# A change to a kernel

A Trainium2 kernel in raw Bass. Each change is traced through the code before it is run; then its result is given, and at the end why.

## The inputs

From the reference program:

~~~python
kernel_name = 'mk_xattn_ffn_d1_seqx_r4_2b3bef'
~~~

The reference program's inputs, by name, type and shape:

~~~text
x: float32 [8, 512, 512]
ctx_2048: float32 [8, 1601, 512]
L0_xattn_wq: float32 [512, 512]
L0_xattn_bq: float32 [512]
L0_xattn_wkv: float32 [1024, 512]
L0_xattn_bkv: float32 [1024]
L0_xattn_wp: float32 [512, 512]
L0_xattn_bp: float32 [512]
L0_ffn_w_gate: float32 [512, 8]
L0_ffn_wi_0: float32 [8, 512, 256]
L0_ffn_wi_1: float32 [8, 512, 256]
L0_ffn_wo: float32 [8, 256, 512]
~~~

## The kernel

This version passes the check below. Parts that the changes do not touch are left out, as marked.

~~~python
import itertools
from contextlib import ExitStack, contextmanager
import concourse.bass as bass
from concourse import mybir
F32 = mybir.dt.float32
F16 = mybir.dt.float16
BF16 = mybir.dt.bfloat16
I32 = mybir.dt.int32
U32 = mybir.dt.uint32
ALU = mybir.AluOpType
ACT = mybir.ActivationFunctionType
AX = mybir.AxisListType
P = 128
B, N, C = 8, 512, 512
M = 1601
H, DH = 16, 32
E, TOPK, FF = 8, 2, 256
# ... lines 18 to 24 left out
WSCALE = 64.0
# ... lines 26 to 29 left out
def phase(nc):
    with ExitStack() as held:
        sems = []
        def sem(name):
            sems.append(held.enter_context(nc.semaphore(name)))
            return sems[-1]
        with nc.Block() as block:
            yield block, sem
        for s in sems:
            nc.gpsimd.sem_clear(s)
        nc.all_engine_barrier()
class Steps:
    def __init__(self, eng, sem):
        self.eng, self.sem, self.n = eng, sem, 0
# ... lines 44 to 47 left out
def sbuf(nc, held, name, shape, dt):
    return held.enter_context(nc.sbuf_tensor(name, shape, dt))
def banks(nc, held, names, dt=F32):
    n = 512 if dt == F32 else 1024
    return [held.enter_context(nc.psum_tensor(x, [P, n], dt)) for x in names]
# ... lines 53 to 62 left out
        def _(pool):
            pool.memset(k["ones"][:, :], 1.0).then_inc(filled, 1)
            pool.wait_ge(filled, 1)
            pool.affine_select(out=k["id32"][:, :], in_=k["ones"][:, :], compare_op=ALU.is_equal, fill=0.0,
                               base=0, pattern=[[-1, P]], channel_multiplier=1).then_inc(cut, 1)
        @block.vector
        def _(dve):
            dve.wait_ge(cut, 1)
            dve.tensor_copy(k["id16"][:, :], k["id32"][:, :])
            dve.tensor_copy(k["idb"][:, :], k["id32"][:, :])
    return k
def quantize_weight(nc, k, tag, w, w_t, s_row=None, s_col=None):
    with ExitStack() as held, phase(nc) as (block, sem):
# ... lines 76 to 84 left out
        loaded, step, quantized, spread, turned, rowed = (
            sem(x) for x in ("w_loaded", "w_step", "w_quantized", "w_spread", "w_turned", "w_rowed"))
        @block.sync
        def _(sp):
            sp.dma_start(w_n[:, :, :], w.rearrange("(t p) c -> p t c", p=P)).then_inc(loaded, 16)
# ... lines 90 to 113 left out
        def _(pe):
            pe.wait_ge(spread, 1)
            for t in range(CC):
                last = pe.matmul(ps_s[:, t * P:(t + 1) * P], k["ones"][:, :], diag[:, t, :], start=True, stop=True)
            last.then_inc(rowed, 1)
            pe.wait_ge(quantized, 1)
            for half in range(2):
                for c in range(2 * half, 2 * half + 2):
                    for t in range(CC):
                        at = (c % 2) * C + t * P
                        last = pe.transpose(ps_t[half][:, at:at + P], w_q[:, t, c * P:(c + 1) * P], k["idb"][:, :])
                last.then_inc(turned, 1)
def split_kv_weight(nc, wkv_t, wkv):
    with ExitStack() as held, phase(nc) as (block, sem):
        raw = sbuf(nc, held, "kv_raw", [P, CC, 2 * C], F32)
        loaded, high = sem("kv_loaded"), sem("kv_high")
        @block.sync
        def _(sp):
            for c in range(CC):
                sp.dma_start(raw[:, c, :], wkv_t[c * P:(c + 1) * P, :]).then_inc(loaded, 16)
        @block.vector
        def _(dve):
            dve.wait_ge(loaded, 16 * CC)
            for c in range(CC):
                dve.tensor_scalar(wkv[:, 0, c, :], raw[:, c, :], WSCALE, None, ALU.mult).then_inc(high, 1)
            for c in range(CC):
                dve.wait_ge(high, c + 1)
                dve.scalar_tensor_tensor(out=wkv[:, 1, c, :], in0=raw[:, c, :], scalar=WSCALE,
                                         in1=wkv[:, 0, c, :], op0=ALU.mult, op1=ALU.subtract)
# ... lines 143 to 145 left out
    done(dve.scalar_tensor_tensor(out=tmp, in0=var, scalar=EPS, in1=tmp, op0=ALU.add, op1=ALU.mult))
    done(dve.tensor_scalar(tmp, tmp, -0.5, 1.5, ALU.mult, ALU.add))
    done(dve.tensor_tensor(rstd, rstd, tmp, ALU.mult))
ROUNDS = 4
# ... lines 150 to 165 left out
TT = B * N // P
TILES = 72
# ... lines 168 to 173 left out
    kind, _, r = job
# ... lines 175 to 193 left out
        self.table = {}
# ... lines 195 to 288 left out
def attention_pass(nc, k, t):
    plan = Plan()
    with phase(nc) as (block, sem):
# ... lines 292 to 305 left out
        xn_out = [sem(f"a_xn_out{n}") for n in range(2)]
# ... lines 307 to 320 left out
        def context_low(eng, b, n):
# ... lines 322 to 325 left out
            eng.tensor_tensor(t["ctx"][:, 1, c, a:e], t["ctx_raw"][p % NRAW][:, 0:e - a], t["ctx"][:, 0, c, a:e],
                              ALU.subtract).then_inc(ctx_split, 1)
        @block.sync
        def _(sp):
# ... lines 330 to 353 left out
            for s in range(FIRST, END):
                for b, _ in plan.at("q_load", s):
# ... lines 356 to 358 left out
                    sp.dma_start(t["xm"][:, :, :],
                                 t["x"][b * N:(b + 1) * N, :].rearrange("(t p) c -> p t c", p=P)).then_inc(q_in, 16)
# ... lines 361 to 371 left out
                for b, _ in plan.at("sx_load", s):
# ... lines 373 to 375 left out
                    sp.dma_start(t["sx_row"][:, :],
                                 t["sx"][b * N:(b + 1) * N][None, :].to_broadcast([P, N])).then_inc(sx_in, 16)
                for b, kb in plan.at("q_store", s):
# ... lines 379 to 382 left out
                    sp.dma_start(t["q_full"][kb, :, b * N:(b + 1) * N], t["xm"][:, kb, :]).then_inc(q_out[i % 2], 16)
# ... lines 384 to 388 left out
                for b, m in plan.at("x2_store", s):
                    sp.wait_ge(x2_ready, b * QT + m + 1)
                    sp.dma_start(token_rows(t["x2"], b, m), t["o_full"][b % 2][:, m, :]).then_inc(x2_out[m], 16)
                for b, m in plan.at("xn_store", s):
# ... lines 393 to 399 stand in the diff
        def _(pe):
            def do_scores(s):
                v, j, g = s // SLOTS, s % SLOTS // GROUPS, s % GROUPS
# ... lines 403 to 540 left out
        def _(act):
            def exponentials(s):
# ... lines 543 to 548 left out
                act.activation(t["p"][s % NP][0:r, 0:len(tiles) * N], t["ps_s"][s % 2][0:r, 0:len(tiles) * N],
                               ACT.Exp, scale=float(DH) ** -0.5 / WSCALE).then_inc(shifted, 1)
# ... lines 551 to 573 left out
            def context_high(b, n):
# ... lines 575 to 580 left out
                act.copy(t["ctx"][:, 0, c, a:e], t["ctx_raw"][p % NRAW][:, 0:e - a]).then_inc(ctx_high, 1)
            for s in range(FIRST, END):
# ... lines 583 to 603 left out
                for b, m in plan.at("q_turned", s):
# ... lines 605 to 608 left out
                    act.copy(t["xq_t"][:, :, m * P:(m + 1) * P],
                             bank(job)[:, :].bitcast(BF16)[:, 0:C].rearrange("p (c n) -> p c n", c=CC)).then_inc(freed(job), 1)
# ... lines 611 to 624 left out
                for b, m in plan.at("turned", s):
# ... lines 626 to 630 left out
                    act.copy(t["oq_t"][:, :, :],
                             bank(job)[:, :].bitcast(BF16)[:, 0:C].rearrange("p (c n) -> p c n", c=CC)).then_inc(freed(job), 1)
# ... lines 633 to 637 left out
                for b, m in plan.at("high", s):
                    i = b * QT + m
                    act.wait_ge(centred, i + 1)
                    if i >= 2:
                        act.wait_ge(xn_out[i % 2], 16 * (i // 2))
# ... lines 643 to 645 left out
                for b, m in plan.at("xn_copy", s):
# ... lines 647 to 649 left out
                    if i >= 2:
                        wait_matmuls(act, ("gate", (i - 2) // QT, (i - 2) % QT))
                    act.copy(t["xn_t"][i % 2][:, :, :, :].rearrange("p s c n -> p (s c n)"),
                             bank(job)[:, :].bitcast(F16)).then_inc(freed(job), 1)
        @block.vector
        def _(dve):
            done = Steps(dve, dve_step)
            def low_probabilities(s):
# ... lines 658 to 662 left out
                high = full.bitcast(BF16).rearrange("p (n two) -> p n two", two=2)[:, :, 1]
# ... lines 664 to 775 left out
                    dve.scalar_tensor_tensor(out=t["xn_parts"][i % 2][:, 1, :], in0=t["o_full"][b % 2][:, m, :],
                                             scalar=t["rstd"][:, m:m + 1], in1=t["xn_parts"][i % 2][:, 0, :],
                                             op0=ALU.mult, op1=ALU.subtract).then_inc(xn_low, 1)
# ... lines 779 to 847 left out
        sb = lambda name, shape, dt=F32: sbuf(nc, held, "a_" + name, shape, dt)
# ... lines 849 to 861 left out
        t["xn_parts"] = [sb(f"xn_parts{n}", [P, 2, C], F16) for n in range(2)]
# ... lines 863 to 874 left out
def judge_range(nc, k, t):
    with ExitStack() as held, phase(nc) as (block, sem):
        sb = lambda name, shape: sbuf(nc, held, "j_" + name, shape, F32)
# ... lines 878 to 898 left out
        def _(pe):
            pe.wait_ge(ready, 1)
            pe.matmul(ps[0:1, 0:1], fit[:, :], k["ones"][:, 0:1], start=True, stop=True).then_inc(summed, 1)
def attention_with_maximum(nc, k, t):
    ROUNDS = [range(0, 8), range(8, KT)]
    with ExitStack() as held:
        sb = lambda name, shape: sbuf(nc, held, "g_" + name, shape, F32)
# ... lines 906 to 920 left out
        with nc.Fori(0, B) as b, nc.Fori(0, NBLK) as kb, phase(nc) as (block, sem):
# ... lines 922 to 929 left out
            def _(sp):
                sp.dma_start(ctx[:, :, :], t["ctx_t"][bass.ds(b, 1), :, :].rearrange("a (c p) n -> p (a c) n", p=P)).then_inc(loaded, 16)
                for n in range(2):
                    sp.dma_start(w[:, n, :, :], t["wkv_t"][:, bass.ds(kb * P + n * C, P)].rearrange("(c p) f -> p c f", p=P)).then_inc(loaded, 16)
                with nc.allow_non_contiguous_dma(reason="one bias for each partition"):
                    sp.dma_start(bk[:, :], t["bkv"][bass.ds(kb * P, P)].rearrange("(p a) -> p a", a=1)).then_inc(loaded, 16)
                sp.dma_start(bv[:, :], t["bkv"][bass.ds(kb * P + C, P)][None, :].to_broadcast([P, P])).then_inc(loaded, 16)
                with nc.allow_non_contiguous_dma(reason="one bias for each partition"):
                    sp.dma_start(bq[:, :], t["bq_in"][bass.ds(kb * P, P)].rearrange("(p a) -> p a", a=1)).then_inc(loaded, 16)
                sp.dma_start(q_t[:, :], t["q_full"][bass.ds(kb, 1), :, bass.ds(b * N, N)].rearrange("a p n -> (a p) n")).then_inc(loaded, 16)
                sp.wait_ge(biased, 1)
                sp.dma_start(t["o"][bass.ds(b * N, N), bass.ds(kb * P, P)].rearrange("(t p) c -> p t c", p=P), out[:, :, :]).then_inc(stored, 16)
                sp.wait_ge(stored, 16)
# ... lines 943 to 985 left out
            def _(act):
                for i in range(len(STEPS)):
                    act.wait_ge(topped, i + 1)
                    if i > 0:
                        act.wait_ge(turned, 2 * i)
                        act.wait_ge(normed, i)
                    act.activation(prob[:, :], ps_s[:, 0:M], ACT.Exp, bias=top[:, 0:1], scale=scale,
                                   accum_out=total[:, 0:1]).then_inc(raised, 1)
# ... lines 994 to 1031 left out
def project_outputs(nc, k, t):
    with ExitStack() as held:
        sb = lambda name, shape, dt=F32: sbuf(nc, held, "u_" + name, shape, dt)
        o, xin, x2 = ([sb(f"{x}{n}", [P, QT, C]) for n in range(2)] for x in ("o", "xin", "x2"))
        oy, y, xn = sb("oy", [P, QT, C]), sb("y", [P, QT, C]), sb("xn", [P, QT, C])
        oq = [sb(f"oq{n}", [P, QT, C], BF16) for n in range(2)]
        oqt = sb("oqt", [P, CC, N], BF16)
        parts = [sb(f"parts{n}", [P, QT, 2, C], F16) for n in range(2)]
# ... lines 1040 to 1048 left out
        with nc.Fori(0, B // ROUNDS) as i, phase(nc) as (block, sem):
# ... lines 1050 to 1054 left out
            o_in, x_in, x2_out, xn_out = (
                [sem(f"u_{x}{n}") for n in range(2)] for x in ("o_in", "x_in", "x2_out", "xn_out"))
            @block.sync
            def _(sp):
                rows = lambda a, n: a[bass.ds(i * (ROUNDS * N) + n * N, N), :].rearrange("(t p) c -> p t c", p=P)
                def load(n):
# ... lines 1061 to 1063 left out
                    sp.dma_start(o[n % 2][:, :, :], rows(t["o"], n)).then_inc(o_in[n % 2], 16)
                    sp.dma_start(xin[n % 2][:, :, :], rows(t["x"], n)).then_inc(x_in[n % 2], 16)
                load(0)
                load(1)
                for n in range(ROUNDS):
                    sp.wait_ge(x2_ready, QT * (n + 1))
                    sp.dma_start(rows(t["x2"], n), x2[n % 2][:, :, :]).then_inc(x2_out[n % 2], 16)
                    if n + 2 < ROUNDS:
# ... lines 1072 to 1078 stand in the diff
            @block.gpsimd
            def _(pool):
                def add_bias(n):
                    pool.wait_ge(x_in[n % 2], 16 * (n // 2 + 1))
                    pool.tensor_tensor(xin[n % 2][:, :, :], xin[n % 2][:, :, :],
                                       t["bp_row"][:, None, :].to_broadcast([P, QT, C]), ALU.add).then_inc(biased, 1)
                add_bias(0)
                for n in range(ROUNDS):
# ... lines 1087 to 1096 left out
                    pool.wait_ge(high, n + 1)
                    pool.tensor_tensor(parts[n % 2][:, :, 1, :], xn[:, :, :], parts[n % 2][:, :, 0, :],
                                       ALU.subtract).then_inc(split, 1)
            @block.scalar
            def _(act):
# ... lines 1102 to 1107 left out
                for n in range(ROUNDS):
# ... lines 1109 to 1113 left out
                    if n >= 1:
                        act.wait_ge(split, n)
# ... lines 1116 to 1120 left out
                    if n >= 2:
                        act.wait_ge(xn_out[n % 2], 16 * (n // 2))
                    act.copy(parts[n % 2][:, :, 0, :], xn[:, :, :]).then_inc(high, 1)
                    for g in range(4):
                        act.wait_ge(xn_turned, 4 * n + g + 1)
                        if n >= 1 and g == 0:
                            act.wait_ge(gated, n)
# ... lines 1128 to 1130 left out
            def _(dve):
                done = Steps(dve, step)
                def quantize(n):
# ... lines 1134 to 1143 left out
                    dve.tensor_scalar(oq[n % 2][:, :, :], o[n % 2][:, :, :], ROUND, None, ALU.subtract).then_inc(quantized, 1)
                def read_logits(n):
                    dve.wait_ge(gated, n + 1)
# ... lines 1147 to 1177 left out
            def _(pe):
# ... lines 1179 to 1198 left out
                for n in range(ROUNDS):
                    if n + 1 < ROUNDS:
                        project(n + 1)
                    for g in range(4):
                        if g == 0:
                            pe.wait_ge(high, n + 1)
                        if g == 2:
                            pe.wait_ge(split, n + 1)
# ... lines 1207 to 1217 left out
                    for m in range(QT):
                        for part in range(2):
                            for c in range(CC):
                                last = pe.matmul(ps_g[:, m * 2 * E:(m + 1) * 2 * E],
                                                 parts_t[:, part, c, m * P:(m + 1) * P], t["gate"][:, c, :],
# ... lines 1223 to 1228 stand in the diff
        raw = [sbuf(nc, held, f"e_raw{n}", [P, 2, 2 * FF], F32) for n in range(PIECES)]
        loaded = [sem(f"e_loaded{n}") for n in range(PIECES)]
        high, split = sem("e_high"), sem("e_split")
        def weight_piece(e, n, part):
            return t["wi"][:, e, part, 2 * n:2 * n + 2, :] if n < 2 else t["wo"][:, e, part, :, :]
        sb = lambda name, shape, dt=F32: sbuf(nc, held, "r_" + name, shape, dt)
        best = sb("best", [P, TT, 8])
        index = sb("index", [P, TT, 8], U32)
        chosen = sb("chosen", [P, TOPK, TT])
# ... lines 1238 to 1242 left out
        gap, ratio, first = (sb(n, [P, TT]) for n in ("gap", "ratio", "first"))
        pos, where_f, where, within_f, within = (
            sb("pos", [P, TOPK, TT]), sb("where_f", [P, TOPK, TT]), sb("where", [P, TOPK, TT], F16),
            sb("within_f", [P, TOPK, TT]), sb("within", [P, TOPK, TT], F16))
        w_high = sb("w_high", [P, TOPK, TT], F16)
        w_low = sb("w_low", [P, TOPK, TT], F16)
# ... lines 1249 to 1260 stand in the diff
        tile_i = sb("tile_i", [1, TILES], I32)
        tile_f = sb("tile_f", [1, TILES])
        passed = sb("passed", [1, TILES, E])
        of_tile = sb("of_tile", [1, TILES])
        before = sb("before", [P, P])
        before_b = sb("before_b", [P, P], BF16)
        ones_b = sb("ones_b", [P, P], BF16)
        ps_before, ps_total, ps_table = banks(nc, held, ["r_pb", "r_pt", "r_ps"])
        made, spread, step, hot_ready, summed, gap_ready, ratio_ready, tile_ready, listed = (
            sem("r_" + n) for n in ("made", "spread", "step", "hot_ready", "summed", "gap_ready", "ratio_ready",
                                    "tile_ready", "listed"))
        marked = [sem(f"r_marked{c}") for c in range(TOPK)]
        @block.gpsimd
        def _(pool):
            pool.iota(experts_i[:, :], [[1, E]], base=0, channel_multiplier=0)
            pool.iota(tile_i[:, :], [[1, TILES]], base=0, channel_multiplier=0)
            pool.iota(lane_i[:, :, :], [[1, P]], base=0, channel_multiplier=0)
            pool.iota(number_i[:, :, :], [[1, TILES]], base=0, channel_multiplier=0)
            pool.iota(block_i[:, :], [[1, TT]], base=0, channel_multiplier=0)
            pool.iota(row_i[:, :], [[1, 1]], base=1, channel_multiplier=1)
            pool.affine_select(out=before[:, :], in_=k["ones"][:, :], compare_op=ALU.is_gt, fill=0.0, base=0,
                               pattern=[[1, P]], channel_multiplier=-1).then_inc(made, 1)
        @block.sync
        def _(sp):
            for e in range(E):
                for n in range(PIECES):
                    if e >= 1:
                        sp.wait_ge(split, PIECES * (e - 1) + n + 1)
                    for h in range(2):
                        if n < 2:
                            sp.dma_start(raw[n][:, :, h * FF:(h + 1) * FF],
                                         (t["wi_0"], t["wi_1"])[h][e, n * 2 * P:(n + 1) * 2 * P, :]
                                         .rearrange("(c p) f -> p c f", p=P)).then_inc(loaded[n], 16)
                        else:
                            sp.dma_start(raw[n][:, h, :], t["w_out"][e, h * P:(h + 1) * P, :]).then_inc(loaded[n], 16)
        @block.scalar
        def _(act):
            def high_pieces(experts):
                for e in experts:
                    for n in range(PIECES):
# ... lines 1301 to 1314 stand in the diff
        def _(pe):
            pe.wait_ge(hot_ready, 1)
            flat = any_hot_b[:, :, :].rearrange("p t e -> p (t e)")
            pe.matmul(ps_before[:, 0:TT * E], before_b[:, :], flat, start=True, stop=True)
            pe.matmul(ps_total[:, 0:TT * E], ones_b[:, :], flat, start=True, stop=True).then_inc(summed, 1)
# ... lines 1320 to 1326 stand in the diff
        @block.vector
        def _(dve):
            done = Steps(dve, step)
            pieces = iter([(e, n) for e in range(E) for n in range(PIECES)])
            def low_pieces(count):
                flat = lambda a: a.rearrange("p a b -> p (a b)")
                for e, n in itertools.islice(pieces, count):
                    dve.wait_ge(high, PIECES * e + n + 1)
                    dve.scalar_tensor_tensor(out=flat(weight_piece(e, n, 1)), in0=flat(raw[n][:, :, :]),
                                             scalar=WSCALE, in1=flat(weight_piece(e, n, 0)), op0=ALU.mult,
                                             op1=ALU.subtract).then_inc(split, 1)
# ... lines 1338 to 1343 left out
            dve.tensor_tensor(gap[:, :], best[:, :, 1], best[:, :, 0], ALU.subtract).then_inc(gap_ready, 1)
# ... lines 1345 to 1379 left out
            done(dve.tensor_tensor(starts[:, :], e_src[:, :], tiles[:, :], ALU.subtract))
            done(dve.tensor_scalar(base[:, :], starts[:, :], float(P), None, ALU.mult))
            done(dve.tensor_tensor(place[:, :, :], src[:, :, :], total[:, :, :], ALU.subtract))
            done(dve.tensor_tensor(place[:, :, :], place[:, :, :], base[:, None, :].to_broadcast([P, TT, E]), ALU.add))
            done(dve.tensor_tensor(flat(place), flat(place), ps_before[:, 0:TT * E], ALU.add))
            low_pieces(2)
            for c in range(TOPK):
# ... lines 1387 to 1393 stand in the diff
            dve.tensor_copy(where[:, :, :], where_f[:, :, :])
            done(dve.scalar_tensor_tensor(out=within_f[:, :, :], in0=where_f[:, :, :], scalar=float(-P), in1=pos[:, :, :],
                                          op0=ALU.mult, op1=ALU.add))
            dve.tensor_copy(within[:, :, :], within_f[:, :, :])
            dve.wait_ge(ratio_ready, 1)
            done(dve.tensor_scalar(first[:, :], ratio[:, :], 1.0, None, ALU.add))
            done(dve.reciprocal(first[:, :], first[:, :]))
            dve.tensor_copy(t["weights"][:, 0, :], first[:, :])
            done(dve.tensor_tensor(t["weights"][:, 1, :], ratio[:, :], first[:, :], ALU.mult))
# ... lines 1403 to 1420 stand in the diff
            done(dve.tensor_reduce(of_tile[:, :], passed[:, :, :], AX.X, ALU.add))
            done(dve.tensor_scalar(of_tile[:, :], of_tile[:, :], -1.0, None, ALU.add))
# ... lines 1423 to 1429 stand in the diff
                                          op0=ALU.mult, op1=ALU.add))
# ... lines 1431 to 1456 stand in the diff
        @block.gpsimd
# ... lines 1458 to 1474 stand in the diff
                sp.wait_ge(y_out[n], 16 * (TILES // NY))
        @block.tensor
        def _(pe):
            def turn_x(n):
# ... lines 1479 to 1486 stand in the diff
                pe.wait_ge(x_copied, n + 1)
                if n >= 2:
                    pe.wait_ge(multiplied, n - 1)
                for m in range(TERMS * CC):
                    c, term = m // TERMS, m % TERMS
                    x_part, w_part = (0, 1, 0)[term], (0, 0, 1)[term]
                    last = pe.matmul(ps_h[n % 2][:, :], xt[n % 2][:, x_part, c, :],
                                     t["wi"][:, bass.ds(e, 1), w_part, c, :].rearrange("p a f -> p (a f)"),
                                     start=(m == 0), stop=(m == TERMS * CC - 1))
                last.then_inc(hidden, 1)
            def turn_inner(n):
                pe.wait_ge(split, n + 1)
# ... lines 1499 to 1506 left out
            def produce(n, e):
                pe.wait_ge(i_copied, n + 1)
                if n >= 2:
                    pe.wait_ge(y_ready, n - 1)
# ... lines 1511 to 1519 left out
            for n in range(TILES + 2):
# ... lines 1521 to 1525 left out
                if n + 1 < TILES:
# ... lines 1527 to 1529 left out
        @block.scalar
        def _(act):
            def finish(n):
# ... lines 1533 to 1538 stand in the diff
                act.wait_ge(hidden, n + 1)
                act.activation(gate[n % 2][:, :], ps_h[n % 2][:, 0:FF], ACT.Silu, scale=1.0 / WSCALE).then_inc(gated, 1)
                act.wait_ge(multiplied, n + 1)
                act.copy(parts[n % 2][:, 0, :], inner[n % 2][:, :]).then_inc(high, 1)
                if n >= 2:
                    finish(n - 2)
            finish(TILES - 2)
            finish(TILES - 1)
        @block.vector
        def _(dve):
            def copy_x(n):
                dve.wait_ge(x_turned, n + 1)
                if n >= 2:
                    dve.wait_ge(hidden, n - 1)
                dve.tensor_copy(xt[n % 2][:, :, :, :].rearrange("p s c n -> p (s c n)"), ps_x[n % 2][:, :]).then_inc(x_copied, 1)
            def copy_inner(n):
                dve.wait_ge(i_turned, n + 1)
                if n >= 2:
# ... lines 1557 to 1612 stand in the diff
    t = {"x": x, "out": out, "ctx_t": ctx_t, "wkv_t": wkv_t, "bkv": bkv, "bq_in": bq, "wi_0": wi_0, "wi_1": wi_1,
         "w_out": w_out}
    for name, shape, dt in (
        ("q_full", (NBLK, P, B * N), F32),
# ... lines 1617 to 1634 stand in the diff
            t["wp_t"] = sbuf(nc, outputs, "wp_t", [P, CC, C], BF16)
            t["o_inv"] = sbuf(nc, outputs, "o_inv", [P, UNITS, HB, QT], F32)
            t["moments"] = sbuf(nc, outputs, "moments", [P, TT, 2], F32)
            with ExitStack() as early:
                t["wkv"] = sbuf(nc, early, "wkv", [P, 2, CC, 2 * C], F16)
                t["wq_t"] = sbuf(nc, early, "wq_t", [P, CC, C], BF16)
                t["bk"], t["bv_row"] = sbuf(nc, early, "bk", [P, NBLK], F32), sbuf(nc, early, "bv_row", [P, C], F32)
                t["sq"], t["bq"] = (sbuf(nc, early, n, [P, NBLK], F32) for n in ("sq", "bq"))
                with ExitStack() as first, phase(nc) as (block, sem):
                    gate_raw = sbuf(nc, first, "gate_raw", [P, CC, E], F32)
                    rows_in, high = sem("rows_in"), sem("gate_high")
                    @block.sync
                    def _(sp):
                        sp.dma_start(t["bp_row"][:, :], bp[None, :].to_broadcast([P, C])).then_inc(rows_in, 16)
                        sp.dma_start(t["bv_row"][:, :], bkv[C:2 * C][None, :].to_broadcast([P, C])).then_inc(rows_in, 16)
                        sp.dma_start(gate_raw[:, :, :], w_gate.rearrange("(c p) e -> p c e", p=P)).then_inc(rows_in, 16)
                        with nc.allow_non_contiguous_dma(reason="one bias for each partition"):
                            sp.dma_start(t["bk"][:, :], bkv[0:C].rearrange("(k p) -> p k", p=P)).then_inc(rows_in, 16)
                            sp.dma_start(t["bq"][:, :], bq.rearrange("(k p) -> p k", p=P)).then_inc(rows_in, 16)
                        sp.wait_ge(rows_in, 80)
                    @block.vector
                    def _(dve):
                        dve.memset(k["eps"][:, :], EPS)
                        dve.wait_ge(rows_in, 80)
                        dve.tensor_scalar(t["bk"][:, :], t["bk"][:, :], WSCALE, None, ALU.mult)
                        dve.tensor_scalar(t["gate"][:, :, 0:E], gate_raw[:, :, :], WSCALE, None, ALU.mult).then_inc(high, 1)
                        dve.wait_ge(high, 1)
                        dve.scalar_tensor_tensor(out=t["gate"][:, :, E:2 * E], in0=gate_raw[:, :, :], scalar=WSCALE,
                                                 in1=t["gate"][:, :, 0:E], op0=ALU.mult, op1=ALU.subtract)
# ... lines 1664 to 1667 left out
            judge_range(nc, k, t)
            unfit = nc.values_load(t["unfit"][0:1, 0:1], min_val=0, max_val=1)
            with nc.If(unfit > 0):
                attention_with_maximum(nc, k, t)
# ... lines 1672 to 1684 stand in the diff
    from concourse import mybir as _mybir
    from concourse.bass_utils import run_bass_kernel_spmd as _run
    nc = _bacc.Bacc("TRN2", target_bir_lowering=False, num_devices=1)
    order = [("x", (0, 1, 2)), ("ctx_2048", (0, 2, 1)), ("L0_xattn_wq", (0, 1)), ("L0_xattn_bq", (0,)),
# ... lines 1689 to 1700 left out
~~~

## The check

Each version is built for the chip and then run in the instruction-level simulator with its race detector on. The run must end, and the outputs must be finite and agree with the reference within bounds. A version can fail by a data race, a semaphore race, a deadlock, NaN or inf, wrong values, a read of memory that it has not written, or a refusal by the build. The simulator fills memory that was never written with NaN and refuses most reads of bytes that still belong to an earlier tile.

## Change 1, to the kernel above

~~~diff
--- before.py
+++ after.py
@@ -393,7 +393,7 @@
                     i = b * QT + m
                     sp.wait_ge(xn_low, i + 1)
                     sp.dma_start(token_rows(t["xn"], b, m),
-                                 t["xn_parts"][i % 2][:, :, :].rearrange("p s c -> p (s c)")).then_inc(xn_out[i % 2], 16)
+                                 t["xn_parts"][i % 2][:, :, :].rearrange("p s c -> p (s c)").bitcast(F32)).then_inc(xn_out[i % 2], 16)
             for n in range(2):
                 sp.wait_ge(xn_out[n], 16 * B * QT // 2)
         @block.tensor
@@ -1072,7 +1072,7 @@
                         load(n + 2)
                     sp.wait_ge(split, n + 1)
                     sp.dma_start(rows(t["xn"], n),
-                                 parts[n % 2][:, :, :, :].rearrange("p t s c -> p t (s c)")).then_inc(xn_out[n % 2], 16)
+                                 parts[n % 2][:, :, :, :].rearrange("p t s c -> p t (s c)").bitcast(F32)).then_inc(xn_out[n % 2], 16)
                 for n in range(2):
                     sp.wait_ge(x2_out[n], 16 * ROUNDS // 2)
                     sp.wait_ge(xn_out[n], 16 * ROUNDS // 2)
@@ -1223,6 +1223,8 @@
                                                  start=(part == 0 and c == 0), stop=(part == 1 and c == CC - 1))
                     last.then_inc(gated, 1)
 PIECES = 3
+VALUES = 6
+NOWHERE = 1 << 20
 MB = FF // P
 def route(nc, k, t):
     with ExitStack() as held, phase(nc) as (block, sem):
@@ -1249,12 +1251,17 @@
         block_i, block_f = sb("block_i", [P, TT], I32), sb("block_f", [P, TT], F16)
         row_i, row_1 = sb("row_i", [P, 1], I32), sb("row_1", [P, 1])
         spare = sb("spare", [P, 1])
-        lane_i, lane = sb("lane_i", [P, P, 1], I32), sb("lane", [P, P, TT], F16)
-        number_i, number = sb("number_i", [P, TILES, 1], I32), sb("number", [P, TILES, TT], F16)
+        lane_i, number_i = sb("lane_i", [P, P, 1], I32), sb("number_i", [P, TILES, 1], I32)
         lane_hot = [sb(f"lane_hot{c}", [P, P, TT], F16) for c in range(TOPK)]
-        tile_hot = [sb(f"tile_hot{c}", [P, TILES, TT], F16) for c in range(TOPK)]
-        marks = [sb(f"marks{c}", [P, 4, TILES, TT], F16) for c in range(TOPK)]
-        table = sb("table", [P, 4, TILES])
+        marks = [sb(f"marks{c}", [P, VALUES, TILES, TT], F16) for c in range(TOPK)]
+        tile_hot = [marks[c][:, VALUES - 1, :, :] for c in range(TOPK)]
+        number = marks[1][:, 2, :, :]
+        lane = marks[1][:, 0:2, :, :].rearrange("p v q n -> p (v q n)")[:, 0:P * TT].rearrange("p (l n) -> p l n", n=TT)
+        second, tile_1, other_tile, other_lane = (
+            sb("second", [P, TOPK, TT]), sb("tile_1", [P, TOPK, TT]), sb("other_tile", [P, TOPK, TT], F16),
+            sb("other_lane", [P, TOPK, TT], F16))
+        partner = sb("partner", [P, TILES])
+        table = sb("table", [P, VALUES, TILES])
         empty, token = sb("empty", [P, TILES]), sb("token", [P, TILES])
         experts_i = sb("experts_i", [P, E], I32)
         experts = sb("experts", [P, E])
@@ -1301,14 +1308,14 @@
                         act.wait_ge(loaded[n], 32 * (e + 1))
                         act.mul(weight_piece(e, n, 0), raw[n][:, :, :], WSCALE).then_inc(high, 1)
             act.wait_ge(made, 1)
-            act.copy(lane[:, :, :], lane_i[:, :, :].to_broadcast([P, P, TT]))
-            act.copy(number[:, :, :], number_i[:, :, :].to_broadcast([P, TILES, TT])).then_inc(spread, 1)
+            act.copy(lane, lane_i[:, :, :].to_broadcast([P, P, TT]))
+            act.copy(number, number_i[:, :, :].to_broadcast([P, TILES, TT])).then_inc(spread, 1)
             act.wait_ge(gap_ready, 1)
             act.activation(ratio[:, :], gap[:, :], ACT.Exp, scale=1.0 / WSCALE).then_inc(ratio_ready, 1)
             high_pieces(range(0, 4))
             for c in range(TOPK):
-                act.wait_ge(tile_ready, c + 1)
-                act.activation(marks[c][:, 0, :, :], tile_hot[c][:, :, :], ACT.Identity,
+                act.wait_ge(tile_ready, TOPK)
+                act.activation(marks[c][:, 0, :, :], tile_hot[c], ACT.Identity,
                                scale=row_1[:, 0:1]).then_inc(marked[c], 1)
                 high_pieces(range(4 + 2 * c, 6 + 2 * c))
         @block.tensor
@@ -1320,7 +1327,7 @@
             for c in range(TOPK):
                 pe.wait_ge(marked[c], 2)
                 for n in range(TT):
-                    last = pe.matmul(ps_table[:, 0:4 * TILES], lane_hot[c][:, :, n],
+                    last = pe.matmul(ps_table[:, 0:VALUES * TILES], lane_hot[c][:, :, n],
                                      marks[c][:, :, :, n].rearrange("p v q -> p (v q)"),
                                      start=(c == 0 and n == 0), stop=(c == TOPK - 1 and n == TT - 1))
             last.then_inc(listed, 1)
@@ -1387,7 +1394,6 @@
                 last = dve.tensor_tensor(hot[:, c, :, :], hot[:, c, :, :], place[:, :, :], ALU.mult)
             done(last)
             done(dve.tensor_reduce(pos[:, :, :], hot[:, :, :, :], AX.X, ALU.add))
-            dve.tensor_copy(t["rows"][:, :, :], pos[:, :, :])
             done(dve.tensor_scalar(where_f[:, :, :], pos[:, :, :], 1.0 / P, -0.5 + 0.5 / P, ALU.mult, ALU.add))
             done(dve.tensor_scalar(where_f[:, :, :], where_f[:, :, :], ROUND, None, ALU.add))
             done(dve.tensor_scalar(where_f[:, :, :], where_f[:, :, :], ROUND, None, ALU.subtract))
@@ -1403,18 +1409,31 @@
             done(dve.tensor_copy(w_high[:, :, :], t["weights"][:, :, :]))
             done(dve.tensor_tensor(w_low[:, :, :], t["weights"][:, :, :], w_high[:, :, :], ALU.subtract))
             low_pieces(2)
+            done(dve.tensor_tensor(second[:, 1, :], pos[:, 1, :], pos[:, 0, :], ALU.is_gt))
+            dve.tensor_scalar(second[:, 0, :], second[:, 1, :], -1.0, 1.0, ALU.mult, ALU.add)
+            done(dve.tensor_scalar(tile_1[:, :, :], where_f[:, :, :], 1.0, None, ALU.add))
+            for c in range(TOPK):
+                dve.tensor_tensor(other_tile[:, c, :], tile_1[:, 1 - c, :], second[:, c, :], ALU.mult)
+                last = dve.tensor_tensor(other_lane[:, c, :], within_f[:, 1 - c, :], second[:, c, :], ALU.mult)
+            done(last)
             dve.wait_ge(spread, 1)
             for c in range(TOPK):
+                dve.tensor_tensor(lane_hot[c][:, :, :], lane, within[:, c, None, :].to_broadcast([P, P, TT]), ALU.is_equal)
+            for c in range(TOPK):
+                dve.tensor_tensor(tile_hot[c], number, where[:, c, None, :].to_broadcast([P, TILES, TT]),
+                                  ALU.is_equal).then_inc(tile_ready, 1)
+            dve.wait_ge(tile_ready, TOPK)
+            low_pieces(1)
+            for c in range(TOPK):
                 over = lambda a: a[:, c, None, :].to_broadcast([P, TILES, TT])
-                dve.tensor_tensor(tile_hot[c][:, :, :], number[:, :, :], over(where), ALU.is_equal).then_inc(tile_ready, 1)
-                dve.wait_ge(tile_ready, c + 1)
-                dve.tensor_tensor(lane_hot[c][:, :, :], lane[:, :, :],
-                                  within[:, c, None, :].to_broadcast([P, P, TT]), ALU.is_equal)
-                dve.tensor_tensor(marks[c][:, 1, :, :], tile_hot[c][:, :, :],
+                dve.tensor_tensor(marks[c][:, 1, :, :], tile_hot[c],
                                   block_f[:, None, :].to_broadcast([P, TILES, TT]), ALU.mult)
+                dve.tensor_tensor(marks[c][:, 2, :, :], tile_hot[c], over(w_high), ALU.mult)
                 low_pieces(2)
-                dve.tensor_tensor(marks[c][:, 2, :, :], tile_hot[c][:, :, :], over(w_high), ALU.mult)
-                dve.tensor_tensor(marks[c][:, 3, :, :], tile_hot[c][:, :, :], over(w_low), ALU.mult).then_inc(marked[c], 1)
+                dve.tensor_tensor(marks[c][:, 3, :, :], tile_hot[c], over(w_low), ALU.mult)
+                dve.tensor_tensor(marks[c][:, 4, :, :], tile_hot[c], over(other_tile), ALU.mult)
+                dve.wait_ge(marked[c], 1)
+                dve.tensor_tensor(tile_hot[c], tile_hot[c], over(other_lane), ALU.mult).then_inc(marked[c], 1)
                 low_pieces(2)
             done(dve.tensor_tensor(passed[:, :, :], tile_f[:, :, None].to_broadcast([1, TILES, E]),
                                    starts[0:1, None, :].to_broadcast([1, TILES, E]), ALU.is_ge))
@@ -1423,7 +1442,7 @@
             dve.tensor_copy(t["expert_of"][:, :], of_tile[:, :])
             low_pieces(3)
             dve.wait_ge(listed, 1)
-            done(dve.tensor_copy(table[:, :, :].rearrange("p v q -> p (v q)"), ps_table[:, 0:4 * TILES]))
+            done(dve.tensor_copy(table[:, :, :].rearrange("p v q -> p (v q)"), ps_table[:, 0:VALUES * TILES]))
             dve.tensor_tensor(t["slot_weight"][:, :], table[:, 2, :], table[:, 3, :], ALU.add)
             dve.tensor_scalar(empty[:, :], table[:, 0, :], 0.0, None, ALU.is_equal)
             done(dve.scalar_tensor_tensor(out=token[:, :], in0=table[:, 1, :], scalar=float(P), in1=table[:, 0, :],
@@ -1431,26 +1450,43 @@
             done(dve.tensor_scalar(empty[:, :], empty[:, :], spare[:, 0:1], None, ALU.mult))
             done(dve.tensor_tensor(token[:, :], token[:, :], empty[:, :], ALU.add))
             dve.tensor_scalar(t["slots"][:, :], token[:, :], -1.0, None, ALU.add)
+            done(dve.tensor_scalar(empty[:, :], table[:, 4, :], 0.5, float(NOWHERE), ALU.is_lt, ALU.mult))
+            done(dve.scalar_tensor_tensor(out=partner[:, :], in0=table[:, 4, :], scalar=float(P), in1=table[:, 5, :],
+                                          op0=ALU.mult, op1=ALU.add))
+            done(dve.scalar_tensor_tensor(out=partner[:, :], in0=partner[:, :], scalar=float(-P), in1=empty[:, :],
+                                          op0=ALU.add, op1=ALU.max))
+            dve.tensor_copy(t["partners"][:, :], partner[:, :])
+            dve.scalar_tensor_tensor(out=t["targets"][:, :], in0=token[:, :], scalar=-1.0, in1=empty[:, :],
+                                     op0=ALU.add, op1=ALU.max)
             done(dve.tensor_scalar(t["slot_weight"][:, :], t["slot_weight"][:, :], 1.0 / WSCALE, None, ALU.mult))
             low_pieces(E * PIECES)
-NX = 4
+NX = 6
 NY = 4
+NZ = 5
+NR = 3
+BEHIND = 6
+ADDED = 4
 def run_experts(nc, k, t):
     with ExitStack() as held, phase(nc) as (block, sem):
         sb = lambda name, shape, dt: sbuf(nc, held, "f_" + name, shape, dt)
-        xs = [sb(f"xs{n}", [P, 2 * C], F16) for n in range(NX)]
+        xs = [sb(f"xs{n}", [P, 2 * C], F32) for n in range(NX)]
         xt = [sb(f"xt{n}", [P, 2, CC, P], F16) for n in range(2)]
         gate = [sb(f"gate{n}", [P, FF], F32) for n in range(2)]
         inner = [sb(f"inner{n}", [P, FF], F32) for n in range(2)]
         parts = [sb(f"parts{n}", [P, 2, FF], F16) for n in range(2)]
         it = [sb(f"it{n}", [P, 2, MB, P], F16) for n in range(2)]
         y = [sb(f"y{n}", [P, C], F32) for n in range(NY)]
+        z = [sb(f"z{n}", [P, C], F32) for n in range(NZ)]
+        other = [sb(f"other{n}", [P, C], F32) for n in range(NR)]
         ps_x = banks(nc, held, ["f_px0", "f_px1"], F16)
         ps_h = banks(nc, held, ["f_ph0", "f_ph1"])
         ps_i = banks(nc, held, ["f_pi0", "f_pi1"], F16)
         ps_y = banks(nc, held, ["f_py0", "f_py1"])
         x_in = [sem(f"f_x_in{n}") for n in range(NX)]
         y_out = [sem(f"f_y_out{n}") for n in range(NY)]
+        z_out = [sem(f"f_z_out{n}") for n in range(NZ)]
+        other_in = [sem(f"f_other_in{n}") for n in range(NR)]
+        cleared, begun, added = sem("f_cleared"), sem("f_begun"), sem("f_added")
         x_turned, x_copied, hidden, gated, multiplied, high, split, i_turned, i_copied, produced, y_ready = (
             sem("f_" + n) for n in ("x_turned", "x_copied", "hidden", "gated", "multiplied", "high", "split",
                                     "i_turned", "i_copied", "produced", "y_ready"))
@@ -1458,17 +1494,39 @@
         def _(pool):
             def gather(n):
                 if n >= NX:
-                    pool.wait_ge(x_turned, n - NX + 1)
+                    pool.wait_ge(begun, n - NX + 1)
                 pool.indirect_dma_start(
-                    out=xs[n % NX][:, :], out_offset=None, in_=t["xn"][:, :],
+                    out=xs[n % NX][:, :], out_offset=None, in_=t["xr"][:, :],
                     in_offset=bass.IndirectOffsetOnAxis(ap=t["slots"][:, n:n + 1], axis=0)).then_inc(x_in[n % NX], 16)
-            for n in range(TILES):
-                gather(n)
+            def gather_other(n):
+                if n == 0:
+                    pool.wait_ge(cleared, 1)
+                if n >= NR:
+                    pool.wait_ge(added, n - NR + 1)
+                if n >= 1:
+                    pool.wait_ge(y_out[(n - 1) % NY], 16 * ((n - 1) // NY + 1))
+                pool.indirect_dma_start(
+                    out=other[n % NR][:, :], out_offset=None, in_=t["ys"][:, :],
+                    in_offset=bass.IndirectOffsetOnAxis(ap=t["partners"][:, n:n + 1], axis=0),
+                    bounds_check=TILES * P - 1, oob_is_err=False).then_inc(other_in[n % NR], 16)
+            def scatter(n):
+                pool.wait_ge(added, n + 1)
+                pool.indirect_dma_start(
+                    out=t["out"][:, :], out_offset=bass.IndirectOffsetOnAxis(ap=t["targets"][:, n:n + 1], axis=0),
+                    in_=z[n % NZ][:, :], in_offset=None,
+                    bounds_check=B * N - 1, oob_is_err=False).then_inc(z_out[n % NZ], 16)
+            for n in range(TILES + BEHIND + 3):
+                if n < TILES:
+                    gather(n)
+                if BEHIND <= n < TILES + BEHIND:
+                    gather_other(n - BEHIND)
+                if n >= BEHIND + 3:
+                    scatter(n - BEHIND - 3)
+            for n in range(NZ):
+                pool.wait_ge(z_out[n], 16 * len(range(n, TILES, NZ)))
         @block.sync
         def _(sp):
             for n in range(TILES):
-                if n % 2 == 1 and n // 2 < TT:
-                    sp.dma_start(t["res"][:, n // 2, :], t["x2"][n // 2 * P:(n // 2 + 1) * P, :]).then_inc(t["res_in"], 16)
                 sp.wait_ge(y_ready, n + 1)
                 sp.dma_start(t["ys"][n * P:(n + 1) * P, :], y[n % NY][:, :]).then_inc(y_out[n % NY], 16)
             for n in range(NY):
@@ -1479,8 +1537,9 @@
                 pe.wait_ge(x_in[n % NX], 16 * (n // NX + 1))
                 if n >= 2:
                     pe.wait_ge(x_copied, n - 1)
+                parts_x = xs[n % NX][:, 0:C].bitcast(F16)
                 for b in range(2 * CC):
-                    last = pe.transpose(ps_x[n % 2][:, b * P:(b + 1) * P], xs[n % NX][:, b * P:(b + 1) * P],
+                    last = pe.transpose(ps_x[n % 2][:, b * P:(b + 1) * P], parts_x[:, b * P:(b + 1) * P],
                                         k["id16"][:, :])
                 last.then_inc(x_turned, 1)
             def hide(n, e):
@@ -1533,6 +1592,7 @@
                 act.wait_ge(produced, n + 1)
                 if n >= NY:
                     act.wait_ge(y_out[n % NY], 16 * (n // NY))
+                    act.wait_ge(begun, n - NY + 1)
                 act.activation(y[n % NY][:, :], ps_y[n % 2][:, :], ACT.Copy,
                                scale=t["slot_weight"][:, n:n + 1]).then_inc(y_ready, 1)
             for n in range(TILES):
@@ -1557,56 +1617,37 @@
                     dve.wait_ge(produced, n - 1)
                 dve.tensor_copy(it[n % 2][:, :, :, :].rearrange("p s m n -> p (s m n)"),
                                 ps_i[n % 2][:, 0:2 * MB * P]).then_inc(i_copied, 1)
+            def begin_sum(n):
+                dve.wait_ge(y_ready, n + 1)
+                if n >= NZ:
+                    dve.wait_ge(z_out[n % NZ], 16 * (n // NZ))
+                dve.scalar_tensor_tensor(out=z[n % NZ][:, :], in0=y[n % NY][:, :], scalar=t["slot_weight"][:, n:n + 1],
+                                         in1=xs[n % NX][:, C:2 * C], op0=ALU.mult,
+                                         op1=ALU.add).then_inc(begun, 1)
+            def add_other(n):
+                dve.wait_ge(other_in[n % NR], 16 * (n // NR + 1))
+                dve.tensor_tensor(z[n % NZ][:, :], z[n % NZ][:, :], other[n % NR][:, :], ALU.add).then_inc(added, 1)
+            for n in range(NR):
+                last = dve.memset(other[n][:, :], 0.0)
+            last.then_inc(cleared, 1)
             copy_x(0)
-            for n in range(TILES):
-                if n >= 1:
+            for n in range(TILES + ADDED):
+                if 1 <= n <= TILES:
                     copy_inner(n - 1)
                 if n + 1 < TILES:
                     copy_x(n + 1)
-                dve.wait_ge(gated, n + 1)
-                dve.scalar_tensor_tensor(out=inner[n % 2][:, :], in0=ps_h[n % 2][:, FF:2 * FF],
-                                         scalar=1.0 / WSCALE, in1=gate[n % 2][:, :], op0=ALU.mult,
-                                         op1=ALU.mult).then_inc(multiplied, 1)
-                dve.wait_ge(high, n + 1)
-                dve.tensor_tensor(parts[n % 2][:, 1, :], inner[n % 2][:, :], parts[n % 2][:, 0, :],
-                                  ALU.subtract).then_inc(split, 1)
-            copy_inner(TILES - 1)
-def combine(nc, t):
-    with ExitStack() as held, phase(nc) as (block, sem):
-        NB = 4
-        rows = [sbuf(nc, held, f"c_rows{n}", [P, TOPK, C], F32) for n in range(NB)]
-        res = t["res"]
-        y_in = [sem(f"c_y_in{n}") for n in range(NB)]
-        out = sem("c_out")
-        first, second = sem("c_first"), sem("c_second")
-        @block.gpsimd
-        def _(pool):
-            for n in range(TT):
-                if n >= NB:
-                    pool.wait_ge(second, n - NB + 1)
-                for c in range(TOPK):
-                    pool.indirect_dma_start(
-                        out=rows[n % NB][:, c, :], out_offset=None, in_=t["ys"][:, :],
-                        in_offset=bass.IndirectOffsetOnAxis(ap=t["rows"][:, c, n:n + 1], axis=0)).then_inc(y_in[n % NB], 16)
-        @block.vector
-        def _(dve):
-            for n in range(TT):
-                if n == 0:
-                    dve.wait_ge(t["res_in"], 16 * TT)
-                dve.wait_ge(y_in[n % NB], 16 * TOPK * (n // NB + 1))
-                dve.scalar_tensor_tensor(out=res[:, n, :], in0=rows[n % NB][:, 0, :],
-                                         scalar=1.0, in1=res[:, n, :],
-                                         op0=ALU.mult, op1=ALU.add).then_inc(first, 1)
-                dve.wait_ge(first, n + 1)
-                dve.scalar_tensor_tensor(out=res[:, n, :], in0=rows[n % NB][:, 1, :],
-                                         scalar=1.0, in1=res[:, n, :],
-                                         op0=ALU.mult, op1=ALU.add).then_inc(second, 1)
-        @block.scalar
-        def _(act):
-            for n in range(TT):
-                act.wait_ge(second, n + 1)
-                act.dma_start(t["out"][n * P:(n + 1) * P, :], res[:, n, :]).then_inc(out, 16)
-            act.wait_ge(out, 16 * TT)
+                if n < TILES:
+                    dve.wait_ge(gated, n + 1)
+                    dve.scalar_tensor_tensor(out=inner[n % 2][:, :], in0=ps_h[n % 2][:, FF:2 * FF],
+                                             scalar=1.0 / WSCALE, in1=gate[n % 2][:, :], op0=ALU.mult,
+                                             op1=ALU.mult).then_inc(multiplied, 1)
+                    dve.wait_ge(high, n + 1)
+                    dve.tensor_tensor(parts[n % 2][:, 1, :], inner[n % 2][:, :], parts[n % 2][:, 0, :],
+                                      ALU.subtract).then_inc(split, 1)
+                if 2 <= n < TILES + 2:
+                    begin_sum(n - 2)
+                if n >= ADDED:
+                    add_other(n - ADDED)
 def program(nc, x, ctx_t, wq, bq, wkv_t, bkv, wp, bp, w_gate, wi_0, wi_1, w_out, out):
     x = x.rearrange("b n c -> (b n) c")
     out = out.rearrange("b n c -> (b n) c")
@@ -1617,18 +1658,18 @@
         ("q_t", (2, NBLK, P, B * N), F16),
         ("sx", (B * N,), F32),
         ("o", (B * N, C), F32),
-        ("x2", (B * N, C), F32),
-        ("xn", (B * N, 2 * C), F16),
+        ("xr", (B * N, 2 * C), F32),
         ("ys", (TILES * P, C), F32),
     ):
         t[name] = nc.dram_tensor("d_" + name, shape, dt).ap()
+    t["xn"], t["x2"] = t["xr"][:, 0:C], t["xr"][:, C:2 * C]
     with ExitStack() as held:
         sb = lambda name, shape, dt=F32: sbuf(nc, held, name, shape, dt)
         k = make_constants(nc, held)
         k["eps"] = sb("eps", [P, 1])
         t["unfit"] = sb("unfit", [1, 1], I32)
         t["gate"], t["logits"] = sb("gate", [P, CC, 2 * E], F16), sb("logits", [P, TT, E])
-        t["rows"], t["weights"] = sb("rows", [P, TOPK, TT], U32), sb("weights", [P, TOPK, TT])
+        t["weights"] = sb("weights", [P, TOPK, TT])
         t["expert_of"] = sb("expert_of", [1, TILES], I32)
         with ExitStack() as outputs:
             t["bp_row"], t["sp_row"] = (sbuf(nc, outputs, n, [P, C], F32) for n in ("bp_row", "sp_row"))
@@ -1672,13 +1713,10 @@
                 project_outputs(nc, k, t)
         t["wi"] = sb("wi_parts", [P, E, 2, CC, 2 * FF], F16)
         t["wo"] = sb("wo_parts", [P, E, 2, MB, C], F16)
-        t["slots"] = sb("slots", [P, TILES], U32)
+        t["slots"], t["partners"], t["targets"] = (sb(n, [P, TILES], U32) for n in ("slots", "partners", "targets"))
         t["slot_weight"] = sb("slot_weight", [P, TILES])
         route(nc, k, t)
-        t["res"] = sb("res", [P, TT, C])
-        t["res_in"] = held.enter_context(nc.semaphore("res_in"))
         run_experts(nc, k, t)
-        combine(nc, t)
 def kernel(**inputs):
     import numpy as _np
     import concourse.bacc as _bacc
~~~

### Trace

1. The diff in order.
- Both xn stores: source bitcast to F32.
- `VALUES = 6` and `NOWHERE = 1 << 20` are new.
- `route` buffers: `tile_hot`, `number` and `lane` become views of `marks`; `second`, `tile_1`, `other_tile`, `other_lane` and `partner` are new.
- `route` ACT: writes through the views and waits `tile_ready` at TOPK.
- `route` PE: 6·72 columns.
- `route` DVE: drops `rows`, reorders the hot masks, adds planes 4 and 5, `partners` and `targets`.
- `run_experts`: 6 `xs` of 2C F32, 5 `z`, 3 `other`; semaphores `z_out`, `other_in`, `cleared`, `begun`, `added`; Pool gets `gather_other` and `scatter`; SP loses the `res` load; ACT gains a `begun` wait; DVE gets `begin_sum` and `add_other`.
- `combine` is removed. `program`: `xr` replaces `xn` and `x2`.

2. DRAM layout. `xr` is (B·N, 2C) F32, with `t["xn"]` as columns 0:C and `t["x2"]` as C:2C. An xn row was 2C F16 = 2048 bytes, which is C F32. The stores bitcast to match, and PE reads back `xs[n % NX][:, 0:C].bitcast(F16)`, giving 1024 F16, that is 8 blocks of 128. The two halves are disjoint. This agrees.

3. Do the aliases in `marks[1]` hold? `lane` needs 128·32 = 4096 elements; planes 0:2 hold 2·72·32 = 4608. `number` is plane 2 and `tile_hot` is plane 5. DVE reads `lane` for both c, then `number` for both c, with an increment each. ACT writes `marks[c][:, 0]` only after `act.wait_ge(tile_ready, TOPK)`, and DVE writes planes 1 and 2 after `dve.wait_ge(tile_ready, TOPK)`. The increments come from DVE instructions later in its FIFO than the `lane` reads. These overwrites are ordered.

4. Plane 5 is overwritten in place: `dve.tensor_tensor(tile_hot[c], tile_hot[c], over(other_lane), ALU.mult)`. ACT's read of `tile_hot[c]` must end first; `dve.wait_ge(marked[c], 1)` can be met only by ACT's increment, because DVE's own follows it. PE waits for 2. PSUM: 6·72 = 432 fp32, within the 512 of one bank that the Trainium skill gives as a matmul's limit.

5. Can the new `marked[c]` wait close a cycle with the weight pieces? For c = 1, ACT first does `high_pieces(range(4, 6))`. Piece (5, 2) needs its load, and SP waits `split` at 3·4 + 2 + 1 = 15. So DVE must have done 15 low pieces before that wait. The printed ones are 2 (after `place`), 2 (after `w_low`), 1, then 2, 2 and 2: 11. At least four more must lie in lines 1338 to 1379, which are left out. For c = 0, 9 are needed and 7 are printed, so that demand is weaker. The printed lines do not decide this; the added `low_pieces(1)` sits where such a count would need it. No deadlock can be claimed.

6. Index arithmetic. With pos 1-based and `where` the tile, `within` is pos − 128·tile. The existing offset `-0.5 + 0.5 / P` makes `where` floor((pos − 1)/128) if pos is 1-based, so lane 1 means within 1; `lane_i` starts at 0, and whether pos is 0-based depends on omitted lines. With 0-based pos = 128q + r the argument lies within half of q, so rounding gives q and `within` = r. This fits the lane iota. Then partner = (tile + 1)·128 + lane − 128, a row of `ys`. Where plane 4 is 0, `empty` is NOWHERE and the max picks it; `bounds_check` drops it. `targets` is token − 1 only for the later slot of each token. Values up to 72 and 127 are exact in F16.

7. Is the partner row stored before `gather_other(n)` reads it? `second` marks the greater position, in a later expert, so the partner is in an earlier tile if each expert starts on a tile boundary (`base` is `starts` times P). Pool has waited for `y_out` of every tile up to n − 1. Each slot's next increment follows `finish`'s wait on that same slot, so counts do not mix. The order holds.

8. Pool loop by hand. `gather(6)` needs `begun` 1, from `begin_sum(0)` in DVE trip 2, which needs x only up to tile 3. At Pool trip 6, `gather_other(0)` waits `cleared`. DVE trip 4 waits `other_in` for tile 0; before that it needs gathers only up to tile 5. At Pool trip 9, `scatter(0)` needs `added` 1 from DVE trip 4. `begin_sum(5)` in trip 7 waits `z_out[0]` at 16, issued at Pool trip 9, which needs `gather(9)`, hence `begun` 4 from DVE trip 5. `finish(4)` needs `begun` 1. Last trip: Pool 80 issues `scatter(71)`; DVE trip 75 adds tile 71. Final waits are 15, 15, 14, 14, 14 times 16. It advances.

9. Buffer reuse. `xs`: `begun` follows `y_ready`, which follows the transposes. `other`: `added` n − 2 before tile n. `y`: SP's read by `y_out`, DVE's by `begun`. Unwritten rows of `other` are zeroed by the memset.

10. DVE reads `z` in `add_other(n)` after `begin_sum(n)`. In middle trips `gather(n + 6)` waits `begun` n + 1 before `gather_other(n)`, whose semaphore DVE awaits. From n = 66 no such gather exists, and `added` n − 2 proves only `begin_sum(n − 1)`. Several DVE instructions stand between the two. The Trainium skill reports one intervening instruction removing the stale read; whether the detector accepts it is open.

11. Follow the weights. The activation in `finish` is unchanged: `act.activation(y[n % NY][:, :], ps_y[n % 2][:, :], ACT.Copy, scale=t["slot_weight"][:, n:n + 1])`. Thus y already holds w/64 · ps_y, the weighted output. The old `combine` added those rows with `scalar=1.0`. Now `begin_sum` has `in0=y[n % NY][:, :], scalar=t["slot_weight"][:, n:n + 1]`, and `slot_weight` still ends with `1.0 / WSCALE`. So z = x2 + y·w/64.

12. Does anything undo it? `add_other` adds the partner's correctly weighted row and scatter writes z. For a token with w = 0.5, the later expert's term is scaled by 1/128 and is all but lost. This affects every token, on every schedule, and stays finite.

13. Space: `xs`, `y`, `z` and `other` grow by 16 + 10 + 6 = 32 KiB per partition, while `res`, 64 KiB, goes. `marks` takes 55296 bytes against 58880 for what it absorbs. Both are covered.

14. Ranking: the double weight in `begin_sum` is certain and reaches every output row. The tail ordering of `z` and the unseen piece count are only possible faults. The forecast is a run that ends with finite but wrong outputs.

Verdict before the run: it gives wrong values (chance of passing: 4 in 100).

### Result

The version failed with a data race.

~~~text
RaceCondition: Single-core race (core 0)
READ(f_z0) without proper synchronization with prior op WRITE(f_z0) which is DVE instruction #2365, but this READ is only synchronized with DVE instructions through #2364.
Prior Instruction I-50931 : DVE TensorScalarPtr wait:S[f_z_out0]>=224 out=[dt.float32@f_z0_set:[[512, 128], [1, 512]]] in=[dt.float32@f_y2_set:[[512, 128], [1, 512]], dt.float32@slot_weight_set+70:[[72, 128], [1, 1]], dt.float32@f_xs4_set+512:[[1024, 128], [1, 512]]] op0=AluOpType.mult reverse0=False op1=AluOpType.add reverse1=False apply_transpose=False is_tensor_scalar_addr=False is_scalar_tensor_tensor=True is_tensor_tensor_scan=False negate_second_output=False  update:S[f_begun]++1
Current Instruction I-50940 : DVE TensorTensor wait:S[f_other_in1]>=384 out=[dt.float32@f_z0_set:[[512, 128], [1, 512]]] in=[dt.float32@f_z0_set:[[512, 128], [1, 512]], dt.float32@f_other1_set:[[512, 128], [1, 512]]] op=AluOpType.add  update:S[f_added]++1
~~~

## Trying a fix

Step 10 found this: tile 70 reads `f_z0` in `add_other`; WRITE is DVE #2365, waits prove DVE only through #2364. `add_other` must wait for `begun` at n + 1. Step 11's double weight also stands: `begin_sum` must use scalar 1.0, since `finish` already weights `y`.

~~~diff
--- before.py
+++ after.py
@@ -1622,8 +1622,9 @@
                 if n >= NZ:
                     dve.wait_ge(z_out[n % NZ], 16 * (n // NZ))
-                dve.scalar_tensor_tensor(out=z[n % NZ][:, :], in0=y[n % NY][:, :], scalar=t["slot_weight"][:, n:n + 1],
+                dve.scalar_tensor_tensor(out=z[n % NZ][:, :], in0=y[n % NY][:, :], scalar=1.0,
                                          in1=xs[n % NX][:, C:2 * C], op0=ALU.mult,
                                          op1=ALU.add).then_inc(begun, 1)
             def add_other(n):
+                dve.wait_ge(begun, n + 1)
                 dve.wait_ge(other_in[n % NR], 16 * (n // NR + 1))
                 dve.tensor_tensor(z[n % NZ][:, :], z[n % NZ][:, :], other[n % NR][:, :], ALU.add).then_inc(added, 1)
~~~

`begin_sum(n)` comes two trips before `add_other(n)` on the same queue, so `begun` reaches n + 1 without further help and the wait adds no cycle; it orders the write of `z` before the read. With scalar 1.0, z is x2 plus the two weighted rows. No buffer or semaphore is added. What remains is a fault in the index tables or the bounds-checked scatter that the race hid; the arithmetic in step 6 speaks against it. Chance of passing: 88 in 100.

The patched version passed the check.

The run confirms that the patched version is free of the race and gives right values; it was not run on a chip. Both hunks went in together, so neither is proven alone. The wait cures the race and gives up no part of the change; for tiles 0 to 69 it only repeats order already there. "`add_other` must wait" is too narrow: `gather_other(n)` could wait for `begun` n + 1 instead.

## Why change 1 failed

The message shows that DVE order does not prove a write finished; the Trainium skill agrees. The removed `combine` had `dve.wait_ge(first, n + 1)` between its two additions.

Second rule: a weight belongs in a product once.

On a chip, three DVE instructions lie between: `add_other(68)`, `begin_sum(71)` and `add_other(69)`. The skill measured one as enough in its cases, so the chip is probably unharmed by this pair; not run.

The trace in hindsight. Step 10 had the right buffer and the right tail, then left it with "whether the detector accepts it is open". A measurement of what a chip tolerated was used to set aside the rule that such a read needs a wait or an explicit drain. Its range was also too wide: "From n = 66 no such gather exists" is true, but other waits still cover the next tiles. Those on `high` in trips 70 and 71 cover tiles 66 to 68, and `y_ready` 72, which leads back to `copy_inner(71)`, covers tile 69. That leaves 70 and 71.

Steps 11 and 12 read the code correctly: `finish` already scales by `slot_weight` and `begin_sum` scaled again. The patched version sets that scalar to 1.0; wrong values from the double weight were not seen in a run, since the race stopped the simulation.

Three smaller slips had no part in the failure. Step 6's sentence on a 1-based pos is false: the offset makes `where` floor(pos/128) for any whole pos (pos = 128 gives 1), and only the 0-based reading that follows is right. Step 9's memset holds for a row only until a gather first writes it; a row dropped later keeps an older tile's data, which is harmless because `targets` drops the same rows. Step 13 names `y` among the buffers that grow, but `NY` is unchanged and the sum is right without it.

Step 14 ranked by certainty of harm, though a race is raised during the run and values are compared after it. Its forecast of a run that ends with wrong outputs was therefore false, and the tail ordering of `z`, which it called only possible, was the reported fault.

To carry over. When a software-pipelined loop gains a later DVE read of a buffer that DVE wrote some trips before, follow the semaphore chain to that write in the tail trips too, where other stages have stopped and their incidental waits are gone.
